# A change to a kernel

A Trainium2 kernel in Tile. Each change is traced through the code before it is run; then its result is given, and at the end why.

## The inputs

From the reference program:

~~~python
kernel_name = 'mk_prb_d1_jaxref_r8_73d949'
_drawn_inputs = setup_inputs
def setup_inputs(seed: int=0):
    np.random.seed(seed)
    _w = jnp.asarray
    def _L0_attn_setup():
        import jax, jax.numpy as jnp
        import numpy as np
        from math import sqrt
        ROPE_BASE = 6000.0
        def _rope_tables(seq_len, rope_dim, dtype):
            inv_freq = 1.0 / ROPE_BASE ** (jnp.arange(0, rope_dim, 2, dtype=jnp.float32) / rope_dim)
            t = jnp.arange(seq_len, dtype=jnp.float32)
            freqs = jnp.outer(t, inv_freq)
            emb = jnp.concatenate([freqs, freqs], axis=-1)
            return (jnp.cos(emb).astype(dtype), jnp.sin(emb).astype(dtype))
        def _rotate_half(x):
            x1, x2 = jnp.split(x, 2, axis=-1)
            return jnp.concatenate([-x2, x1], axis=-1)
        key = jax.random.key(seed)
        k1, k2, k3 = jax.random.split(key, 3)
        B, S, D = (2, 256, 128)
        H, DK = (16, 64)
        x = jax.random.normal(k1, (B, S, D), dtype=jnp.float32)
        W_qkv = jax.random.normal(k2, (3, H, DK, D), dtype=jnp.float32) * 0.02
        W_o = jax.random.normal(k3, (D, H * DK), dtype=jnp.float32) * 0.02
        return {'x': x, 'W_qkv': W_qkv, 'W_o': W_o}
    _L0_attn_in = _L0_attn_setup()
    def _L0_ffn_setup():
        import jax, jax.numpy as jnp
        import numpy as np
        TOP_K = 2
        key = jax.random.key(seed)
        ks = jax.random.split(key, 5)
        B, T, D, F, E = (2, 256, 128, 512, 8)
        x = jax.random.normal(ks[0], (B, T, D), dtype=jnp.float32)
        router_w = jax.random.normal(ks[1], (D, E + 1), dtype=jnp.float32) * 0.02
        router_b = jax.random.normal(ks[2], (E + 1,), dtype=jnp.float32) * 0.02
        w1 = jax.random.normal(ks[3], (E, D, F), dtype=jnp.float32) * 0.02
        w2 = jax.random.normal(ks[4], (E, F, D), dtype=jnp.float32) * 0.02
        return {'x': x, 'router_w': router_w, 'router_b': router_b, 'w1': w1, 'w2': w2}
    _L0_ffn_in = _L0_ffn_setup()
    _d = {'L0_attn_x': _L0_attn_in['x'], 'L0_attn_W_qkv': _L0_attn_in['W_qkv'], 'L0_attn_W_o': _L0_attn_in['W_o'], 'L0_ffn_router_w': _L0_ffn_in['router_w'], 'L0_ffn_router_b': _L0_ffn_in['router_b'], 'L0_ffn_w1': _L0_ffn_in['w1'], 'L0_ffn_w2': _L0_ffn_in['w2']}
    _x0 = _d['L0_attn_x']
    _d['L0_attn_x'] = jax.random.normal(jax.random.fold_in(jax.random.key(seed), 1), (32, 256, 128), dtype=_x0.dtype)
    del _x0
    return _d
def setup_inputs(seed=0):
    import zlib
    import numpy as np
    out = dict(_drawn_inputs(seed))
    spreads = {}
    factors = {'L0_ffn_router_b': 4.64,
     'L0_ffn_w1': 5.693,
     'L0_ffn_w2': 5.602,
     'L0_attn_W_qkv': 2.808,
     'L0_attn_W_o': 2.831}
    for name, (base, spread) in spreads.items():
        noise = np.random.default_rng([zlib.crc32(name.encode()), seed]).standard_normal(out[name].shape)
        drawn = base * np.exp(spread * noise) if base else spread * noise
        out[name] = jnp.asarray(drawn.astype(out[name].dtype))
    for name, factor in factors.items():
        out[name] = (out[name] * factor).astype(out[name].dtype)
    return out
~~~

## The kernel

This version passes the check below.

~~~python
import math
from contextlib import ExitStack
import numpy as np
import concourse.bass as bass
import concourse.tile as tile
from concourse import mybir
from concourse.masks import make_identity
from concourse._compat import with_exitstack
F32 = mybir.dt.float32
F32R = mybir.dt.float32r
BF16 = mybir.dt.bfloat16
I32 = mybir.dt.int32
U32 = mybir.dt.uint32
AF = mybir.ActivationFunctionType
ALU = mybir.AluOpType
AX = mybir.AxisListType
PSUM = bass.MemoryType.PSUM
DRAM = bass.MemoryType.DRAM
P = 128
SEQ = 256
D = 128
H = 16
DK = 64
FF = 512
E = 8
E1 = 9
GT = 512
BLK = 512
BIG = 1.0e30
ROPE_BASE = 6000.0
def n_blocks(ntok):
    return 2 * ntok // BLK + E
@with_exitstack
def tile_attention_moe(
    ctx: ExitStack,
    tc: tile.TileContext,
    x: bass.AP,
    wqk: bass.AP,
    wv: bass.AP,
    wo: bass.AP,
    rw: bass.AP,
    rb: bass.AP,
    w1: bass.AP,
    w2: bass.AP,
    rope: bass.AP,
    mask: bass.AP,
    tri: bass.AP,
    iota: bass.AP,
    out: bass.AP,
):
    nc = tc.nc
    NB_, S_, D_ = x.shape
    NTOK = NB_ * S_
    NT = NTOK // P
    NG = NTOK // GT
    NBLK = n_blocks(NTOK)
    NSLOT = NBLK * BLK
    NJ = NTOK // BLK
    xf = x.rearrange("b s d -> (b s) d")
    of = out.rearrange("b s d -> (b s) d")
    def grp(ap, g):
        return ap[g * GT : (g + 1) * GT, :].rearrange("(n p) d -> p n d", p=P)
    dram = ctx.enter_context(tc.tile_pool(name="dram", bufs=1, space=DRAM))
    dr3 = ctx.enter_context(tc.tile_pool(name="dr3", bufs=3, space=DRAM))
    cp = ctx.enter_context(tc.tile_pool(name="cp", bufs=1))
    p1 = ctx.enter_context(tc.tile_pool(name="p1", bufs=1))
    p2 = ctx.enter_context(tc.tile_pool(name="p2", bufs=2))
    p3 = ctx.enter_context(tc.tile_pool(name="p3", bufs=3))
    p4 = ctx.enter_context(tc.tile_pool(name="p4", bufs=4))
    psA = ctx.enter_context(tc.tile_pool(name="psA", bufs=2, space=PSUM))
    psS = ctx.enter_context(tc.tile_pool(name="psS", bufs=2, space=PSUM))
    psT = ctx.enter_context(tc.tile_pool(name="psT", bufs=2, space=PSUM))
    psO = ctx.enter_context(tc.tile_pool(name="psO", bufs=1, space=PSUM))
    psY = ctx.enter_context(tc.tile_pool(name="psY", bufs=1, space=PSUM))
    xnd = dram.tile([NTOK, D], F32, name="xnd")
    xnt = dram.tile([NG, P, 2, GT], F32, name="xnt")
    accd = dram.tile([NTOK, D], F32, name="accd")
    xg = dram.tile([NSLOT + NTOK, D], F32, name="xg")
    yg = dram.tile([NSLOT + P, D], F32, name="yg")
    wsc = dram.tile([E * P, 4 * FF], F32, name="wsc")
    ident = cp.tile([P, P], F32, name="ident")
    make_identity(nc, ident)
    rope_sb = cp.tile([P, 2, SEQ], F32, name="rope_sb")
    nc.sync.dma_start(rope_sb, rope)
    mask_sb = cp.tile([P, 384], F32, name="mask_sb")
    nc.sync.dma_start(mask_sb, mask)
    eps = cp.tile([P, 1], F32, name="eps")
    nc.vector.memset(eps, 1e-5)
    cosb = rope_sb[:, 0:1, :].to_broadcast([P, 2, SEQ])
    sinb = rope_sb[:, 1:2, :].to_broadcast([P, 2, SEQ])
    def split(hi, lo, src):
        nc.scalar.copy(hi, src)
        nc.vector.tensor_tensor(out=lo, in0=src, in1=hi.bitcast(F32), op=ALU.subtract)
    def mm3(ps, ah, al, bh, bl, first=True, last=True):
        nc.tensor.matmul(ps, ah, bh, start=first, stop=False)
        nc.tensor.matmul(ps, ah, bl, start=False, stop=False)
        nc.tensor.matmul(ps, al, bh, start=False, stop=last)
    NQK = 2 * 2 * 4 * P
    wqk_h = cp.tile([P, NQK], F32R, name="wqk_h")
    wqk_l = cp.tile([P, NQK], F32R, name="wqk_l")
    wv_h = cp.tile([P, H * DK], F32R, name="wv_h")
    wv_l = cp.tile([P, H * DK], F32R, name="wv_l")
    wo_h = cp.tile([P, 8, P], F32R, name="wo_h")
    wo_l = cp.tile([P, 8, P], F32R, name="wo_l")
    rw_h = cp.tile([P, 16], F32R, name="rw_h")
    rw_l = cp.tile([P, 16], F32R, name="rw_l")
    def load_split(hi, lo, src, n):
        for c in range(0, n, 512):
            m = min(512, n - c)
            t = p2.tile([P, 512], F32, tag="hg", name="wtmp")
            nc.sync.dma_start(t[:, :m], src[:, c : c + m])
            split(hi[:, c : c + m], lo[:, c : c + m], t[:, :m])
    rwt = cp.tile([P, 16], F32, name="rwt")
    nc.vector.memset(rwt, 0.0)
    nc.sync.dma_start(rwt[:, :E1], rw)
    split(rw_h, rw_l, rwt)
    load_split(wqk_h, wqk_l, wqk, NQK)
    load_split(wv_h, wv_l, wv, H * DK)
    load_split(wo_h.rearrange("p a b -> p (a b)"), wo_l.rearrange("p a b -> p (a b)"), wo, H * DK)
    rbb = cp.tile([P, E1], F32, name="rbb")
    nc.sync.dma_start(rbb, rb.partition_broadcast(P))
    tri_sb = cp.tile([P, P], BF16, name="tri_sb")
    ones_sb = cp.tile([P, P], BF16, name="ones_sb")
    trit = p2.tile([P, P], F32, tag="trit", name="trit", bufs=1)
    nc.sync.dma_start(trit, tri)
    nc.vector.tensor_copy(tri_sb, trit)
    nc.vector.memset(ones_sb, 1.0)
    NIO = iota.shape[1]
    iota_sb = cp.tile([P, NIO], F32, name="iota_sb")
    nc.sync.dma_start(iota_sb, iota)
    io_e = iota_sb[:, 0:E1]
    io_blk = iota_sb[:, 16 : 16 + NBLK]
    io_thr = iota_sb[:, 16 + NBLK : 16 + NBLK + NJ]
    io_p = iota_sb[:, NIO - 1 : NIO]
    io_tri = iota_sb[:, NIO - 65 : NIO - 1]
    mean = cp.tile([P, NT], F32, name="mean")
    rstd = cp.tile([P, NT], F32, name="rstd")
    def stats(g0, g1):
        n = (g1 - g0) * 4
        mv = p1.tile([P, NT, 2], F32, tag="mv", name="mv")
        for g in range(g0, g1):
            xt = p3.tile([P, 4, D], F32, tag="xt", name="xt")
            nc.sync.dma_start(xt, grp(xf, g))
            for i in range(4):
                bs = p4.tile([P, 6], F32, tag="bs", name="bs")
                nc.vector.bn_stats(out=bs, in_=xt[:, i, :])
                nc.vector.bn_aggr(out=mv[:, g * 4 + i, :], in_=bs)
        sl = slice(g0 * 4, g1 * 4)
        nc.vector.tensor_copy(mean[:, sl], mv[:, sl, 0])
        sd = p1.tile([P, NT], F32, tag="sd", name="sd")
        nc.scalar.activation(sd[:, sl], mv[:, sl, 1], AF.Sqrt, bias=eps)
        nc.vector.reciprocal(rstd[:, sl], sd[:, sl])
    lg = cp.tile([P, NT, E1], F32, name="lg")
    def norm(g):
        xt = p3.tile([P, 4, D], F32, tag="xt", name="xt")
        nc.sync.dma_start(xt, grp(xf, g))
        xn = p2.tile([P, 4, D], F32, tag="xn", name="xn")
        for i in range(4):
            t = g * 4 + i
            nc.vector.tensor_scalar(
                out=xn[:, i, :], in0=xt[:, i, :], scalar1=mean[:, t : t + 1], scalar2=rstd[:, t : t + 1],
                op0=ALU.subtract, op1=ALU.mult,
            )
        nc.sync.dma_start(grp(xnd, g), xn)
        ps = psA.tile([P, GT], F32, tag="psA", name="ps_xt")
        for i in range(4):
            nc.tensor.transpose(ps[:, i * P : (i + 1) * P], xn[:, i, :], ident)
        hl = p2.tile([P, 2, GT], F32R, tag="xhl", name="xhl")
        split(hl[:, 0, :], hl[:, 1, :], ps)
        nc.sync.dma_start(xnt[g], hl.bitcast(F32))
        pl = psA.tile([P, 4, 128], F32, tag="psA", name="ps_lg")
        for i in range(4):
            mm3(pl[:, i, 0:16], hl[:, 0, i * P : (i + 1) * P], hl[:, 1, i * P : (i + 1) * P], rw_h, rw_l)
        nc.vector.tensor_tensor(
            out=lg[:, g * 4 : g * 4 + 4, :], in0=pl[:, :, 0:E1],
            in1=rbb.unsqueeze(1).to_broadcast([P, 4, E1]), op=ALU.add,
        )
    def proj_steps(g, hq):
        st = {}
        def load():
            hl = p2.tile([P, 2, GT], F32R, tag="xhl2", name="xhl2")
            nc.sync.dma_start(hl.bitcast(F32), xnt[g])
            st["hl"] = hl
            st["dq"] = dr3.tile([8, DK, 2, GT], F32, tag="dq", name="dq")
            st["r1"] = p2.tile([P, 2, GT], F32, tag="r1", name="r1")
            st["r2"] = p2.tile([P, 2, GT], F32, tag="r2", name="r2")
            st["n"] = p1.tile([P, 2, 2, GT], F32, tag="nn", name="nn")
        def wcols(q, k):
            c = ((q * 2 + hq) * 4 + k) * P
            return wqk_h[:, c : c + P], wqk_l[:, c : c + P]
        def rot(q):
            hl = st["hl"]
            xs = []
            for k in range(2):
                wh, wl = wcols(q, k)
                ps = psA.tile([P, 2, SEQ], F32, tag="psA", name="ps_x")
                mm3(ps, wh, wl, hl[:, 0, :], hl[:, 1, :])
                a = p2.tile([P, 2, SEQ], F32, tag=f"ma{k}", name="ma", bufs=1)
                b = p2.tile([P, 2, SEQ], F32, tag=f"mb{k}", name="mb", bufs=1)
                nc.vector.tensor_tensor(out=a, in0=ps, in1=cosb, op=ALU.mult)
                nc.vector.tensor_tensor(out=b, in0=ps, in1=sinb, op=ALU.mult)
                xs.append((a, b))
            (x1c, x1s), (x2c, x2s) = xs
            v = lambda t: t[:, q, :].rearrange("p (a b) -> p a b", a=2)
            nc.gpsimd.tensor_tensor(out=v(st["r1"]), in0=x1c, in1=x2s, op=ALU.subtract)
            nc.gpsimd.tensor_tensor(out=v(st["r2"]), in0=x2c, in1=x1s, op=ALU.add)
        def keep(q):
            hl = st["hl"]
            for k in range(2):
                wh, wl = wcols(q, 2 + k)
                ps = psA.tile([P, GT], F32, tag="psA", name="ps_n")
                mm3(ps, wh, wl, hl[:, 0, :], hl[:, 1, :])
                nc.scalar.copy(st["n"][:, k, q, :], ps)
        def bounce():
            dq = st["dq"]
            f = lambda t: t.rearrange("p a b -> p (a b)")
            dv = dq.rearrange("h r a b -> h r (a b)")
            nc.sync.dma_start(dv[:, 0:16, :], f(st["r1"]))
            nc.sync.dma_start(dv[:, 16:32, :], f(st["r2"]))
            for k in range(2):
                nc.sync.dma_start(dv[4 * k : 4 * k + 4, 32:64, :], f(st["n"][:, k]))
            qk = p2.tile([P, 4, 2, GT], F32, tag="qk", name="qk")
            src = dq.rearrange("(j w) r a b -> (w r) j a b", w=2)
            for j in range(4):
                nc.sync.dma_start(qk[:, j], src[:, j])
            st["qk"] = qk
            st["v"] = p2.tile([P, 4, 8 * DK], F32, tag="v", name="v")
        def val(i):
            hl = st["hl"]
            ps = psA.tile([P, 8 * DK], F32, tag="psA", name="ps_v")
            c = slice(hq * 8 * DK, (hq + 1) * 8 * DK)
            t = slice(i * P, (i + 1) * P)
            mm3(ps, hl[:, 0, t], hl[:, 1, t], wv_h[:, c], wv_l[:, c])
            nc.scalar.copy(st["v"][:, i, :], ps)
        steps = [
            lambda: (load(), rot(0)), lambda: rot(1), lambda: keep(0), lambda: (keep(1), bounce()),
            lambda: val(0), lambda: val(1), lambda: val(2), lambda: val(3),
        ]
        return st, steps
    ysum = {}
    def attn_steps(g, hq, st):
        def pair(j, b):
            qk, v = st["qk"], st["v"]
            if b == 0:
                st["o"] = psO.tile([P, GT], F32, tag="psO", name="ps_o")
            po = st["o"]
            t0 = b * SEQ
            s = [psS.tile([P, 384], F32, tag="psS", name="ps_s") for _ in range(2)]
            for c in range(2):
                for w in range(2):
                    r = slice(w * DK, (w + 1) * DK)
                    o = s[w][:, 0:P] if c == 0 else s[w][:, P:384]
                    nc.tensor.matmul(
                        o, qk[r, j, 0, t0 + c * P : t0 + (c + 1) * P], qk[r, j, 1, t0 : t0 + (c + 1) * P],
                        start=True, stop=True,
                    )
            nm = p4.tile([P, 4], F32, tag="nm", name="nm")
            sm = p4.tile([P, 4], F32, tag="sm", name="sm")
            rs = p4.tile([P, 4], F32, tag="rs", name="rs")
            pr = []
            for w in range(2):
                e = p4.tile([P, 384], F32, tag="pr", name="pr")
                pr.append(e)
                for c in range(2):
                    q = slice(0, P) if c == 0 else slice(P, 384)
                    k = slice(2 * w + c, 2 * w + c + 1)
                    nc.vector.tensor_tensor_reduce(
                        out=s[w][:, q], in0=s[w][:, q], in1=mask_sb[:, q], scale=-0.125, scalar=3.0e38,
                        op0=ALU.add, op1=ALU.min, accum_out=nm[:, k],
                    )
                    nc.scalar.activation(e[:, q], s[w][:, q], AF.Exp, bias=nm[:, k], scale=-1.0, accum_out=sm[:, k])
            nc.vector.reciprocal(rs, sm)
            for w in range(2):
                e = pr[w]
                for c in range(2):
                    q = slice(0, P) if c == 0 else slice(P, 384)
                    nc.vector.tensor_scalar(
                        out=e[:, q], in0=e[:, q], scalar1=rs[:, 2 * w + c : 2 * w + c + 1], scalar2=None, op0=ALU.mult
                    )
                pt = psT.tile([P, 384], F32, tag="psT", name="ps_t")
                for c in range(3):
                    nc.tensor.transpose(pt[:, c * P : (c + 1) * P], e[:, c * P : (c + 1) * P], ident)
                et = p3.tile([P, 384], F32, tag="et", name="et")
                nc.scalar.copy(et, pt)
                oo = po[w * DK : (w + 1) * DK, t0 : t0 + SEQ]
                hc = (2 * j + w) * DK
                nc.tensor.matmul(oo, v[:, 2 * b, hc : hc + DK], et[:, 0:SEQ], start=True, stop=False)
                nc.tensor.matmul(oo[:, P:], v[:, 2 * b + 1, hc : hc + DK], et[:, SEQ:], start=False, stop=True)
        def mix(j):
            po = st["o"]
            oh = p2.tile([P, GT], F32R, tag="oh", name="oh")
            ol = p2.tile([P, GT], F32R, tag="ol", name="ol")
            split(oh, ol, po)
            c = hq * 4 + j
            if c == 0:
                ysum[g] = psY.tile([P, GT], F32, tag="psY", name="ps_y")
            mm3(ysum[g], wo_h[:, c, :], wo_l[:, c, :], oh, ol, first=c == 0, last=c == 7)
            if c == 7:
                finish(g)
        steps = []
        for j in range(4):
            steps.append(lambda j=j: pair(j, 0))
            steps.append(lambda j=j: (pair(j, 1), mix(j)))
        return steps
    def finish(g):
        ys = p2.tile([P, GT], F32, tag="ys", name="ys")
        nc.scalar.copy(ys, ysum[g])
        ps = psA.tile([P, 4, P], F32, tag="psA", name="ps_at")
        for i in range(4):
            nc.tensor.transpose(ps[:, i, :], ys[:, i * P : (i + 1) * P], ident)
        xt = p3.tile([P, 4, D], F32, tag="xt", name="xt")
        nc.sync.dma_start(xt, grp(xf, g))
        nc.vector.tensor_tensor(out=xt, in0=xt, in1=ps, op=ALU.add)
        nc.sync.dma_start(grp(accd, g), xt)
    gate = cp.tile([P, NT, 2], F32, name="gate")
    gid = cp.tile([P, NT], F32, name="gid")
    slot = cp.tile([P, 2, NT], I32, name="slot")
    gslot = cp.tile([P, 2, NT], I32, name="gslot")
    bidx = cp.tile([P, NBLK], I32, name="bidx")
    def zero_fill():
        z = p1.tile([P, D], F32, tag="zz", name="zz")
        nc.vector.memset(z, 0.0)
        n = NSLOT // P
        for i in range(0, n, 8):
            nc.gpsimd.dma_start(xg[i * P : (i + 8) * P, :].rearrange("(n p) d -> p n d", p=P), z.unsqueeze(1).to_broadcast([P, 8, D]))
        nc.gpsimd.dma_start(yg[NSLOT:, :], z)
    def expert_weights():
        for e in range(E):
            t = p2.tile([P, 2, FF], F32, tag="wt", name="ewt")
            nc.sync.dma_start(t[:, 0, :], w1[e])
            nc.sync.dma_start(t[:, 1, :], w2[e])
            hl = p2.tile([P, 2, 2, FF], F32R, tag="wt", name="ehl")
            split(hl[:, 0], hl[:, 1], t)
            nc.sync.dma_start(wsc[e * P : (e + 1) * P, :], hl.bitcast(F32).rearrange("p a b c -> p (a b c)"))
    def route():
        B3 = [P, NT, E1]
        n3 = NT * E1
        big = [p2.tile([P, 4 * FF], F32, tag="wt", name="r_big") for _ in range(2)]
        view = lambda k, i: big[k][:, i * n3 : (i + 1) * n3].rearrange("p (a b) -> p a b", b=E1)
        mx = p1.tile([P, NT], F32, tag="r_a", name="r_a")
        nc.vector.tensor_reduce(out=mx, in_=lg, axis=AX.X, op=ALU.max)
        pb = view(0, 0)
        nc.vector.tensor_tensor(out=pb, in0=lg, in1=mx.unsqueeze(2).to_broadcast(B3), op=ALU.subtract)
        nc.scalar.activation(pb, pb, AF.Exp)
        sm = p1.tile([P, NT], F32, tag="r_a", name="r_s")
        nc.vector.tensor_reduce(out=sm, in_=pb, axis=AX.X, op=ALU.add)
        nc.vector.reciprocal(sm, sm)
        nc.vector.tensor_tensor(out=pb, in0=pb, in1=sm.unsqueeze(2).to_broadcast(B3), op=ALU.mult)
        tv = p2.tile([P, NT, 8], F32, tag="xb", name="r_tv")
        ti = p2.tile([P, NT, 8], U32, tag="hg", name="r_ti")
        for t in range(NT):
            nc.vector.max(out=tv[:, t, :], in_=pb[:, t, :])
            nc.vector.max_index(out=ti[:, t, :], in_max=tv[:, t, :], in_values=pb[:, t, :])
        nc.vector.tensor_copy(gate, tv[:, :, 0:2])
        ix = p1.tile([P, 2, NT], F32, tag="r_ix", name="r_ix")
        for c in range(2):
            nc.vector.tensor_copy(ix[:, c, :], ti[:, :, c])
        oh = [view(0, 1), view(0, 2)]
        for c in range(2):
            nc.vector.tensor_tensor(
                out=oh[c], in0=ix[:, c, :].unsqueeze(2).to_broadcast(B3),
                in1=io_e.unsqueeze(1).to_broadcast(B3), op=ALU.is_equal,
            )
        t0 = p1.tile([P, NT], F32, tag="r_a", name="r_t0")
        nc.vector.tensor_tensor(out=gid, in0=oh[0][:, :, E], in1=gate[:, :, 0], op=ALU.mult)
        nc.vector.tensor_tensor(out=t0, in0=oh[1][:, :, E], in1=gate[:, :, 1], op=ALU.mult)
        nc.vector.tensor_tensor(out=gid, in0=gid, in1=t0, op=ALU.add)
        m = p1.tile(B3, BF16, tag="r_m", name="r_m")
        nc.vector.tensor_tensor(out=m, in0=oh[0], in1=oh[1], op=ALU.add)
        pre = view(1, 0)
        tot = pb
        HT = min(32, NT)
        for dst, lhs in ((pre, tri_sb), (tot, ones_sb)):
            for a in range(0, NT, HT):
                ps = psA.tile([P, HT, E1], F32, tag="psA", name="ps_r")
                nc.tensor.matmul(ps, lhs, m[:, a : a + HT, :], start=True, stop=True)
                nc.vector.tensor_copy(dst[:, a : a + HT, :], ps)
        cum = [view(1, 1), view(1, 2)]
        cur, k, i = tot, 1, 0
        while k < NT:
            nxt = cum[i]
            nc.vector.tensor_copy(nxt[:, 0:k, :], cur[:, 0:k, :])
            nc.vector.tensor_tensor(out=nxt[:, k:, :], in0=cur[:, k:, :], in1=cur[:, : NT - k, :], op=ALU.add)
            cur, k, i = nxt, 2 * k, 1 - i
        nc.vector.tensor_tensor(out=pre, in0=pre, in1=cur, op=ALU.add)
        nc.vector.tensor_tensor(out=pre, in0=pre, in1=tot, op=ALU.subtract)
        cnt = cur[:, NT - 1, 0:E]
        cmp_ = p1.tile([P, E, NJ], F32, tag="r_cmp", name="r_cmp")
        nc.vector.tensor_tensor(
            out=cmp_, in0=cnt.unsqueeze(2).to_broadcast([P, E, NJ]),
            in1=io_thr.unsqueeze(1).to_broadcast([P, E, NJ]), op=ALU.is_gt,
        )
        nb = p1.tile([P, E], F32, tag="r_nb", name="r_nb")
        nc.vector.tensor_reduce(out=nb, in_=cmp_, axis=AX.X, op=ALU.add)
        c2 = p1.tile([P, E, E], F32, tag="r_c2", name="r_c2")
        nc.vector.tensor_tensor(
            out=c2, in0=nb.unsqueeze(1).to_broadcast([P, E, E]),
            in1=io_tri.rearrange("p (a b) -> p a b", a=E), op=ALU.mult,
        )
        beg = p1.tile([P, E], F32, tag="r_beg", name="r_beg")
        end = p1.tile([P, E], F32, tag="r_end", name="r_end")
        nc.vector.tensor_reduce(out=beg, in_=c2, axis=AX.X, op=ALU.add)
        nc.vector.tensor_tensor(out=end, in0=beg, in1=nb, op=ALU.add)
        base = p1.tile([P, E1], F32, tag="r_base", name="r_base")
        nc.vector.memset(base, float(NSLOT))
        nc.vector.tensor_scalar(out=base[:, 0:E], in0=beg, scalar1=float(BLK), scalar2=None, op0=ALU.mult)
        nc.vector.tensor_tensor(out=pre, in0=pre, in1=base.unsqueeze(1).to_broadcast(B3), op=ALU.add)
        for c in range(2):
            nc.vector.tensor_tensor(out=oh[c], in0=oh[c], in1=pre, op=ALU.mult)
            nc.vector.tensor_reduce(out=t0, in_=oh[c], axis=AX.X, op=ALU.add)
            nc.vector.tensor_copy(slot[:, c, :], t0)
            nc.vector.tensor_scalar(out=t0, in0=t0, scalar1=float(NSLOT), scalar2=None, op0=ALU.min)
            nc.vector.tensor_copy(gslot[:, c, :], t0)
        be = big[0][:, 3 * n3 : 3 * n3 + NBLK * E].rearrange("p (a b) -> p a b", b=E)
        nc.vector.tensor_tensor(
            out=be, in0=io_blk.unsqueeze(2).to_broadcast([P, NBLK, E]),
            in1=end.unsqueeze(1).to_broadcast([P, NBLK, E]), op=ALU.is_ge,
        )
        ej = p1.tile([P, NBLK], F32, tag="r_ej", name="r_ej")
        nc.vector.tensor_reduce(out=ej, in_=be, axis=AX.X, op=ALU.add)
        nc.vector.tensor_scalar(out=ej, in0=ej, scalar1=float(E - 1), scalar2=float(P), op0=ALU.min, op1=ALU.mult)
        nc.vector.tensor_scalar(out=ej, in0=ej, scalar1=io_p, scalar2=None, op0=ALU.add)
        nc.vector.tensor_copy(bidx, ej)
    def scatter(g):
        xn = p2.tile([P, 4, D], F32, tag="xn", name="xn")
        nc.sync.dma_start(xn, grp(xnd, g))
        for i in range(4):
            for c in range(2):
                t = g * 4 + i
                nc.gpsimd.indirect_dma_start(
                    out=xg[:, :], out_offset=bass.IndirectOffsetOnAxis(ap=slot[:, c, t : t + 1], axis=0),
                    in_=xn[:, i, :], in_offset=None,
                )
    def block(j):
        wt = p2.tile([P, 2, 2, FF], F32R, tag="wt", name="wt")
        nc.gpsimd.indirect_dma_start(
            out=wt.bitcast(F32).rearrange("p a b c -> p (a b c)"), out_offset=None, in_=wsc[:, :],
            in_offset=bass.IndirectOffsetOnAxis(ap=bidx[:, j : j + 1], axis=0),
        )
        xb = p2.tile([P, 4, D], F32, tag="xb", name="xb")
        rows = slice(j * BLK, (j + 1) * BLK)
        nc.sync.dma_start(xb, xg[rows, :].rearrange("(n p) d -> p n d", p=P))
        ps = psT.tile([P, BLK], F32, tag="psT", name="ps_xb")
        for i in range(4):
            nc.tensor.transpose(ps[:, i * P : (i + 1) * P], xb[:, i, :], ident)
        hl = p2.tile([P, 2, BLK], F32R, tag="xhl", name="xbl")
        split(hl[:, 0], hl[:, 1], ps)
        py = psY.tile([P, BLK], F32, tag="psY", name="ps_my")
        for f in range(4):
            fc = slice(f * P, (f + 1) * P)
            ph = psA.tile([P, BLK], F32, tag="psA", name="ps_h")
            mm3(ph, wt[:, 0, 0, fc], wt[:, 1, 0, fc], hl[:, 0, :], hl[:, 1, :])
            hg = p2.tile([P, BLK], F32, tag="hg", name="hg")
            nc.scalar.activation(hg, ph, AF.Gelu)
            hh = p2.tile([P, 2, BLK], F32R, tag="hh", name="hh")
            nc.vector.tensor_copy(hh[:, 0], hg)
            nc.vector.tensor_tensor(out=hh[:, 1], in0=hg, in1=hh[:, 0].bitcast(F32), op=ALU.subtract)
            mm3(py, wt[:, 0, 1, fc], wt[:, 1, 1, fc], hh[:, 0], hh[:, 1], first=f == 0, last=f == 3)
        ys = p2.tile([P, BLK], F32, tag="ys", name="mys")
        nc.scalar.copy(ys, py)
        pt = psT.tile([P, 4, P], F32, tag="psT", name="ps_yt")
        for i in range(4):
            nc.tensor.transpose(pt[:, i, :], ys[:, i * P : (i + 1) * P], ident)
        yt = p2.tile([P, 4, D], F32, tag="oh", name="yt")
        nc.scalar.copy(yt, pt)
        nc.sync.dma_start(yg[rows, :].rearrange("(n p) d -> p n d", p=P), yt)
    def combine(g):
        xn = p2.tile([P, 4, D], F32, tag="xn", name="xn")
        nc.sync.dma_start(xn, grp(xnd, g))
        ac = p3.tile([P, 4, D], F32, tag="xt", name="xt")
        nc.sync.dma_start(ac, grp(accd, g))
        yy = [p2.tile([P, 4, D], F32, tag=("xb", "hg")[c], name="yy") for c in range(2)]
        for i in range(4):
            t = g * 4 + i
            for c in range(2):
                nc.gpsimd.indirect_dma_start(
                    out=yy[c][:, i, :], out_offset=None, in_=yg[:, :],
                    in_offset=bass.IndirectOffsetOnAxis(ap=gslot[:, c, t : t + 1], axis=0),
                )
        for i in range(4):
            t = g * 4 + i
            for src, gt in ((xn, gid[:, t : t + 1]), (yy[0], gate[:, t, 0:1]), (yy[1], gate[:, t, 1:2])):
                nc.vector.scalar_tensor_tensor(
                    out=ac[:, i, :], in0=src[:, i, :], scalar=gt, in1=ac[:, i, :], op0=ALU.mult, op1=ALU.add
                )
        nc.sync.dma_start(grp(of, g), ac)
    stats(0, 1)
    norm(0)
    if NG > 1:
        stats(1, NG)
    units = [(g, hq) for g in range(NG) for hq in range(2)]
    zero_fill()
    st, steps = proj_steps(*units[0])
    for s in steps:
        s()
    expert_weights()
    extra = [lambda g=g: norm(g) for g in range(1, NG)]
    per = max(1, -(-len(extra) // max(1, (NG - 1))))
    extra += [route] + [lambda g=g: scatter(g) for g in range(NG)]
    mid = NG
    for u, (g, hq) in enumerate(units):
        if u == mid:
            while extra:
                extra.pop(0)()
            for j in range(NBLK):
                block(j)
            extra = [lambda g=g: combine(g) for g in range(NG)]
            done = 0
        for _ in range(2):
            if extra and (u < mid or done < g):
                extra.pop(0)()
                if u >= mid:
                    done += 1
        a = attn_steps(g, hq, st)
        nst, nsteps = ({}, [])
        if u + 1 < len(units):
            nst, nsteps = proj_steps(*units[u + 1])
        for i in range(8):
            a[i]()
            if i < len(nsteps):
                nsteps[i]()
        st = nst
    for f in extra:
        f()
_INS = ["x", "wqk", "wv", "wo", "rw", "rb", "w1", "w2", "rope", "mask", "tri", "iota"]
def constants(ntok):
    inv = (1.0 / np.float32(ROPE_BASE) ** (np.arange(0, 32, 2, dtype=np.float32) / np.float32(32))).astype(np.float32)
    ang = np.outer(np.arange(SEQ, dtype=np.float32), inv).astype(np.float32)
    rope = np.stack([np.cos(ang), np.sin(ang)]).astype(np.float32)
    rope = np.ascontiguousarray(np.tile(rope.transpose(2, 0, 1), (8, 1, 1)))
    dm = np.triu(np.full((P, P), -BIG, np.float32), 1)
    mask = np.concatenate([dm, np.zeros((P, P), np.float32), dm], axis=1)
    tri = np.triu(np.ones((P, P), np.float32), 1)
    nblk, nj = n_blocks(ntok), ntok // BLK
    row = np.zeros(16 + nblk + nj + 65, np.float32)
    row[:E1] = np.arange(E1)
    row[16 : 16 + nblk] = np.arange(nblk)
    row[16 + nblk : 16 + nblk + nj] = np.arange(nj) * BLK
    row[16 + nblk + nj : -1] = np.tril(np.ones((E, E), np.float32), -1).ravel()
    iota = np.tile(row, (P, 1)).astype(np.float32)
    iota[:, -1] = np.arange(P)
    return {"rope": rope, "mask": mask, "tri": tri, "iota": iota}
def layout(L0_attn_x, L0_attn_W_qkv, L0_attn_W_o, L0_ffn_router_w, L0_ffn_router_b, L0_ffn_w1, L0_ffn_w2):
    w = np.asarray(L0_attn_W_qkv)
    qk = w[:2].reshape(2, 2, 8, DK, D)
    parts = [qk[:, :, :, 0:16], qk[:, :, :, 16:32], qk[:, :, 0:4, 32:64], qk[:, :, 4:8, 32:64]]
    qk = np.stack([p.reshape(2, 2, P, D) for p in parts], axis=2)
    wqk = qk.reshape(2 * 2 * 4 * P, D).T
    wv = w[2].reshape(H * DK, D).T
    wo = np.asarray(L0_attn_W_o).T.reshape(8, P, D).transpose(1, 0, 2).reshape(P, 8 * D)
    w2 = np.asarray(L0_ffn_w2).reshape(E, 4, P, D).transpose(0, 2, 1, 3).reshape(E, P, 4 * D)
    d = {
        "x": L0_attn_x, "wqk": wqk, "wv": wv, "wo": wo, "rw": L0_ffn_router_w, "rb": L0_ffn_router_b,
        "w1": L0_ffn_w1, "w2": w2,
    }
    d = {k: np.ascontiguousarray(v) for k, v in d.items()}
    d.update(constants(L0_attn_x.shape[0] * L0_attn_x.shape[1]))
    return d
def kernel(**inputs):
    import concourse.bacc as bacc
    from concourse.bass_utils import run_bass_kernel_spmd
    data = layout(**inputs)
    nc = bacc.Bacc("TRN2", target_bir_lowering=False, num_devices=1)
    arrays, args = {}, []
    for name in _INS:
        a = data[name]
        arrays[f"in_{name}"] = a
        args.append(nc.dram_tensor(f"in_{name}", a.shape, mybir.dt.from_np(a.dtype), kind="ExternalInput").ap())
    shape = data["x"].shape
    args.append(nc.dram_tensor("out_0", shape, F32, kind="ExternalOutput").ap())
    with tile.TileContext(nc) as tc:
        tile_attention_moe(tc, *args)
    r = run_bass_kernel_spmd(nc, [arrays], core_ids=[0])
    return r.results[0]["out_0"]
~~~

## The check

Each version is built for the chip and then run in the instruction-level simulator with its race detector on. The run must end, and the outputs must be finite and agree with the reference within bounds. A version can fail by a data race, a semaphore race, a deadlock, NaN or inf, wrong values, a read of memory that it has not written, or a refusal by the build. The simulator fills memory that was never written with NaN and refuses most reads of bytes that still belong to an earlier tile. Tile gives a tile its slot at its first write; tiles of one tag take their slots in the order in which the code first writes them, while other ready work may be reordered; a deadlock over slots is found when the kernel is built. The race detector takes semaphore waits and drains, with what follows from them, as order. Queue order serves between TensorE's matmuls and transposes, except in the row-tile case below; on another engine it does not order a compute instruction's write after an earlier compute instruction's read, whatever the distance. It also counts as data races, when nothing orders them, two engines on one PSUM bank and 32-partition quadrant, reads included; two matmuls from different row tiles of one tiling mode into one bank and quadrant; and two Pool instructions in which different Q7 cores both read or both write the same 16 partitions, the cores being counted from each operand's start partition. A wait on an engine's compute instruction covers its earlier compute instructions. Most reads of SBUF or PSUM bytes last written under another tensor's name are refused, padding included.

## Change 1, to the kernel above

~~~diff
--- before.py
+++ after.py
@@ -67,6 +67,7 @@
     p2 = ctx.enter_context(tc.tile_pool(name="p2", bufs=2))
     p3 = ctx.enter_context(tc.tile_pool(name="p3", bufs=3))
     p4 = ctx.enter_context(tc.tile_pool(name="p4", bufs=4))
+    p6 = ctx.enter_context(tc.tile_pool(name="p6", bufs=6))
     psA = ctx.enter_context(tc.tile_pool(name="psA", bufs=2, space=PSUM))
     psS = ctx.enter_context(tc.tile_pool(name="psS", bufs=2, space=PSUM))
     psT = ctx.enter_context(tc.tile_pool(name="psT", bufs=2, space=PSUM))
@@ -219,10 +220,10 @@
             nc.sync.dma_start(dv[:, 16:32, :], f(st["r2"]))
             for k in range(2):
                 nc.sync.dma_start(dv[4 * k : 4 * k + 4, 32:64, :], f(st["n"][:, k]))
-            qk = p2.tile([P, 4, 2, GT], F32, tag="qk", name="qk")
+            qk = [p6.tile([P, 2, GT], F32, tag="qk", name="qk") for _ in range(4)]
             src = dq.rearrange("(j w) r a b -> (w r) j a b", w=2)
             for j in range(4):
-                nc.sync.dma_start(qk[:, j], src[:, j])
+                nc.sync.dma_start(qk[j], src[:, j])
             st["qk"] = qk
             st["v"] = p2.tile([P, 4, 8 * DK], F32, tag="v", name="v")
         def val(i):
@@ -238,70 +239,71 @@
         ]
         return st, steps
     ysum = {}
-    def attn_steps(g, hq, st):
-        def pair(j, b):
-            qk, v = st["qk"], st["v"]
-            if b == 0:
-                st["o"] = psO.tile([P, GT], F32, tag="psO", name="ps_o")
-            po = st["o"]
-            t0 = b * SEQ
-            s = [psS.tile([P, 384], F32, tag="psS", name="ps_s") for _ in range(2)]
+    class Step:
+        pass
+    def scores(p):
+        qk, t0 = p.st["qk"][p.j], p.b * SEQ
+        s = [psS.tile([P, 384], F32, tag="psS", name="ps_s") for _ in range(2)]
+        for c in range(2):
+            for w in range(2):
+                r = slice(w * DK, (w + 1) * DK)
+                o = s[w][:, 0:P] if c == 0 else s[w][:, P:384]
+                nc.tensor.matmul(
+                    o, qk[r, 0, t0 + c * P : t0 + (c + 1) * P], qk[r, 1, t0 : t0 + (c + 1) * P],
+                    start=True, stop=True,
+                )
+        nm = p4.tile([P, 4], F32, tag="nm", name="nm")
+        p.sm = p4.tile([P, 4], F32, tag="sm", name="sm")
+        p.pr = []
+        for w in range(2):
+            e = p6.tile([P, 384], F32, tag="pr", name="pr")
+            p.pr.append(e)
             for c in range(2):
-                for w in range(2):
-                    r = slice(w * DK, (w + 1) * DK)
-                    o = s[w][:, 0:P] if c == 0 else s[w][:, P:384]
-                    nc.tensor.matmul(
-                        o, qk[r, j, 0, t0 + c * P : t0 + (c + 1) * P], qk[r, j, 1, t0 : t0 + (c + 1) * P],
-                        start=True, stop=True,
-                    )
-            nm = p4.tile([P, 4], F32, tag="nm", name="nm")
-            sm = p4.tile([P, 4], F32, tag="sm", name="sm")
-            rs = p4.tile([P, 4], F32, tag="rs", name="rs")
-            pr = []
-            for w in range(2):
-                e = p4.tile([P, 384], F32, tag="pr", name="pr")
-                pr.append(e)
-                for c in range(2):
-                    q = slice(0, P) if c == 0 else slice(P, 384)
-                    k = slice(2 * w + c, 2 * w + c + 1)
-                    nc.vector.tensor_tensor_reduce(
-                        out=s[w][:, q], in0=s[w][:, q], in1=mask_sb[:, q], scale=-0.125, scalar=3.0e38,
-                        op0=ALU.add, op1=ALU.min, accum_out=nm[:, k],
-                    )
-                    nc.scalar.activation(e[:, q], s[w][:, q], AF.Exp, bias=nm[:, k], scale=-1.0, accum_out=sm[:, k])
-            nc.vector.reciprocal(rs, sm)
-            for w in range(2):
-                e = pr[w]
-                for c in range(2):
-                    q = slice(0, P) if c == 0 else slice(P, 384)
-                    nc.vector.tensor_scalar(
-                        out=e[:, q], in0=e[:, q], scalar1=rs[:, 2 * w + c : 2 * w + c + 1], scalar2=None, op0=ALU.mult
-                    )
-                pt = psT.tile([P, 384], F32, tag="psT", name="ps_t")
-                for c in range(3):
-                    nc.tensor.transpose(pt[:, c * P : (c + 1) * P], e[:, c * P : (c + 1) * P], ident)
-                et = p3.tile([P, 384], F32, tag="et", name="et")
-                nc.scalar.copy(et, pt)
-                oo = po[w * DK : (w + 1) * DK, t0 : t0 + SEQ]
-                hc = (2 * j + w) * DK
-                nc.tensor.matmul(oo, v[:, 2 * b, hc : hc + DK], et[:, 0:SEQ], start=True, stop=False)
-                nc.tensor.matmul(oo[:, P:], v[:, 2 * b + 1, hc : hc + DK], et[:, SEQ:], start=False, stop=True)
-        def mix(j):
-            po = st["o"]
+                q = slice(0, P) if c == 0 else slice(P, 384)
+                k = slice(2 * w + c, 2 * w + c + 1)
+                nc.vector.tensor_tensor_reduce(
+                    out=s[w][:, q], in0=s[w][:, q], in1=mask_sb[:, q], scale=-0.125, scalar=3.0e38,
+                    op0=ALU.add, op1=ALU.min, accum_out=nm[:, k],
+                )
+                nc.scalar.activation(e[:, q], s[w][:, q], AF.Exp, bias=nm[:, k], scale=-1.0, accum_out=p.sm[:, k])
+    def flip(p):
+        rs = p4.tile([P, 4], F32, tag="rs", name="rs")
+        nc.vector.reciprocal(rs, p.sm)
+        p.et = []
+        for w in range(2):
+            e = p.pr[w]
+            for c in range(2):
+                q = slice(0, P) if c == 0 else slice(P, 384)
+                nc.vector.tensor_scalar(
+                    out=e[:, q], in0=e[:, q], scalar1=rs[:, 2 * w + c : 2 * w + c + 1], scalar2=None, op0=ALU.mult
+                )
+            pt = psT.tile([P, 384], F32, tag="psT", name="ps_t")
+            for c in range(3):
+                nc.tensor.transpose(pt[:, c * P : (c + 1) * P], e[:, c * P : (c + 1) * P], ident)
+            et = p4.tile([P, 384], F32, tag="et", name="et")
+            nc.scalar.copy(et, pt)
+            p.et.append(et)
+    def mix_in(p):
+        st, j, b, t0 = p.st, p.j, p.b, p.b * SEQ
+        if b == 0:
+            st["o"] = psO.tile([P, GT], F32, tag="psO", name="ps_o")
+        po, v = st["o"], st["v"]
+        for w in range(2):
+            et = p.et[w]
+            oo = po[w * DK : (w + 1) * DK, t0 : t0 + SEQ]
+            hc = (2 * j + w) * DK
+            nc.tensor.matmul(oo, v[:, 2 * b, hc : hc + DK], et[:, 0:SEQ], start=True, stop=False)
+            nc.tensor.matmul(oo[:, P:], v[:, 2 * b + 1, hc : hc + DK], et[:, SEQ:], start=False, stop=True)
+        if b == 1:
             oh = p2.tile([P, GT], F32R, tag="oh", name="oh")
             ol = p2.tile([P, GT], F32R, tag="ol", name="ol")
             split(oh, ol, po)
-            c = hq * 4 + j
+            c = p.hq * 4 + j
             if c == 0:
-                ysum[g] = psY.tile([P, GT], F32, tag="psY", name="ps_y")
-            mm3(ysum[g], wo_h[:, c, :], wo_l[:, c, :], oh, ol, first=c == 0, last=c == 7)
+                ysum[p.g] = psY.tile([P, GT], F32, tag="psY", name="ps_y")
+            mm3(ysum[p.g], wo_h[:, c, :], wo_l[:, c, :], oh, ol, first=c == 0, last=c == 7)
             if c == 7:
-                finish(g)
-        steps = []
-        for j in range(4):
-            steps.append(lambda j=j: pair(j, 0))
-            steps.append(lambda j=j: (pair(j, 1), mix(j)))
-        return steps
+                finish(p.g)
     def finish(g):
         ys = p2.tile([P, GT], F32, tag="ys", name="ys")
         nc.scalar.copy(ys, ysum[g])
@@ -498,28 +500,43 @@
     per = max(1, -(-len(extra) // max(1, (NG - 1))))
     extra += [route] + [lambda g=g: scatter(g) for g in range(NG)]
     mid = NG
+    todo = []
+    sts = {0: st}
+    flow = []
     for u, (g, hq) in enumerate(units):
-        if u == mid:
-            while extra:
-                extra.pop(0)()
-            for j in range(NBLK):
-                block(j)
-            extra = [lambda g=g: combine(g) for g in range(NG)]
-            done = 0
-        for _ in range(2):
-            if extra and (u < mid or done < g):
-                extra.pop(0)()
-                if u >= mid:
-                    done += 1
-        a = attn_steps(g, hq, st)
-        nst, nsteps = ({}, [])
-        if u + 1 < len(units):
-            nst, nsteps = proj_steps(*units[u + 1])
-        for i in range(8):
-            a[i]()
-            if i < len(nsteps):
-                nsteps[i]()
-        st = nst
+        for j in range(4):
+            for b in range(2):
+                p = Step()
+                p.u, p.g, p.hq, p.j, p.b = u, g, hq, j, b
+                flow.append(p)
+    def tick(i):
+        if i < len(flow):
+            p = flow[i]
+            p.st = sts[p.u]
+            scores(p)
+        if 0 <= i - 1 < len(flow):
+            flip(flow[i - 1])
+        if 0 <= i - 2 < len(flow):
+            mix_in(flow[i - 2])
+    done = 0
+    for i in range(len(flow) + 2):
+        u, k = divmod(i, 8)
+        if k == 0 and u < len(units):
+            if u == mid:
+                while extra:
+                    extra.pop(0)()
+                for j in range(NBLK):
+                    block(j)
+                extra = [lambda g=g: combine(g) for g in range(NG)]
+            if u + 1 < len(units):
+                sts[u + 1], todo = proj_steps(*units[u + 1])
+        if k % 4 == 0 and extra and (u < mid or done < u // 2 - 1):
+            extra.pop(0)()
+            if u >= mid:
+                done += 1
+        tick(i)
+        if todo:
+            todo.pop(0)()
     for f in extra:
         f()
 _INS = ["x", "wqk", "wv", "wo", "rw", "rb", "w1", "w2", "rope", "mask", "tri", "iota"]
~~~

### Trace

1. Hunks in order.
   - Pools: a new SBUF pool `p6`, `bufs=6`.
   - `bounce`: `qk` changes from one `[P, 4, 2, GT]` tile (p2) to four `[P, 2, GT]` tiles (p6, tag "qk"), each filled by its own DMA.
   - `attn_steps` is replaced by `scores` (psS, `nm`, `sm`, `pr` in p6), `flip` (`rs`, psT, `et` now in p4) and `mix_in` (psO, `oh`/`ol`, psY, `finish`).
   - Main loop: a flat list `flow` of steps. `tick(i)` emits `scores(i)`, `flip(i-1)`, `mix_in(i-2)`, then one projection step. The MoE phase (`block(j)` for all j) is emitted at `i = 8*mid`, `k == 0`.

2. Numbers. x is (32, 256, 128), so NTOK = 8192, NG = 16, there are 32 units and `flow` has 256 entries. `mid = 16`, and NBLK = 2*8192/512 + 8 = 40. The loop runs i = 0..257.

3. SBUF space per partition. `qk` goes from 2*16384 = 32768 bytes to 6*4096 = 24576. `pr` grows by 2*1536 = 3072 and `et` by 1536. The net change is -3584 bytes, so no shortage comes from it.

4. `qk` slots. Does a unit's second set of four stall on six slots? Unit 0 takes slots 0–3. Unit 1's `bounce` is projection step 3, emitted after tick 3. Its first two tiles take the free slots. The third needs unit 0's `qk[0]`, last read by `scores(1)`, and the fourth needs `qk[1]`, last read by `scores(3)`. Both are emitted by tick 3, ahead of `bounce`, so every release precedes its request. The DMA `nc.sync.dma_start(qk[j], src[:, j])` fills all of tile j: `src[:, j]` is 128 x 2 x 512.

5. `scores` at tick 8(u+1) reads `sts[u+1]["qk"]`. Eight projection steps are popped over the eight ticks of unit u, so `bounce` and all four `val` calls have been emitted. Unit 0's steps run in full before the loop. No key is missing.

6. `pr`, `et`, `sm`, `rs` rings. `scores(i)` writes two `pr` tiles; those of i-1 are still unread and those of i-2 were read by `flip` one tick earlier, so four live tiles fit in six. `flip(i-1)` writes two `et` tiles while those of i-2 wait for `mix_in`: four live in four slots. The slots it reuses belong to i-3, whose `mix_in` was emitted in the previous tick. `sm` has one tile per step and four slots. These close.

7. `v`: unit u+1's `v` is written from k = 4. With two slots it needs unit u-1's, last read by `mix_in` at k = 1 of unit u. It is free in time.

8. `psO` has one slot. `mix_in` with b = 0 opens it, and b = 1 ends with `split(oh, ol, po)`, one tick later. The next b = 0 comes after that. Closed.

9. `psY` has one slot and two users: `ysum[p.g]`, opened at c = 0 and last read by `nc.scalar.copy(ys, ysum[g])` in `finish`, and `py` in `block`. Is `ysum` closed when the blocks are emitted? Unit 15 is g = 7, hq = 1, covering flow entries 120..127. At the end of tick 127 the emitted work is `scores(127)`, `flip(126)` and `mix_in(125)`. Entry 126 is j = 3, b = 0; entry 127 is j = 3, b = 1, whose `mix_in` does c = 7 and calls `finish(7)`. At i = 128, before `tick(128)`, `if u == mid:` emits all 40 blocks. `flip(127)` and `mix_in(126)` follow in tick 128, and `mix_in(127)` in tick 129. So `ysum[7]`, opened in unit 14, still holds the only psY slot when block 0 asks for it. In the former code the last `mix(3)` of unit 15 preceded the blocks.

10. Can the scheduler simply run the tail of unit 15 ahead of block 0's `py`? Its first matmul waits for the release of `ysum[7]`, and other ready work may be reordered, so the question is whether the tail itself needs anything behind the blocks. `flip(127)` takes `pt = psT.tile(...)`, tag "psT". Each block takes two tiles of that same tag, `ps_xb` and `ps_yt`, and all 80 are first written in code before `flip(127)`'s. Tiles of one tag get their slots in that order, so `flip(127)`'s `pt` must come after block 39's `ps_yt`.

11. The cycle follows. Block 0's `ps_yt` is written by a transpose of `ys`, which is copied from `py`. `py` needs the psY slot of `ysum[7]`. That slot is released after `finish(7)`, which needs `mix_in(127)`, whose matmuls read `p.et` from `flip(127)`. `flip(127)`'s `et` copies a `pt` ordered behind block 0's `ps_yt`. Nothing can break this: psY has one slot, and psT's order is fixed.

12. A second cycle goes through tag "oh": each block's `yt` uses it, and `mix_in(127)`'s `oh` comes behind all 40. `finish(7)`'s `ps_at` is likewise behind the blocks' `ps_h` in psA. Either alone suffices.

13. Remaining places. `combine(g)` is held by `done < u // 2 - 1`: at u = 16 groups up to 6 are allowed, whose `finish` has been emitted. The leftover combines come after the loop, behind `finish(15)` at i = 257. `extra` holds 15 + 1 + 16 = 32 entries, drained two per unit over 16 units. These hold.

14. Weighing: space, ring depths and data flow hold in the printed lines. The pipeline leaves two steps of unit 15 unfinished across the MoE phase, while `ysum[7]` keeps the only psY slot the blocks need, and those steps need slots ordered after the blocks. The circular wait is present on every schedule, and should be found while the kernel is built, before any value is computed. The forecast is a deadlock.

Verdict before the run: it deadlocks (chance of passing: 3 in 100).

### Result

The version deadlocked.

~~~text
DeadlockException: Deadlock detected!
Tile wt_9049 (needed by I-9052, InstDMACopy from kernel.py::438) is waiting for a slot of tag 'wt' (without tag= or offset=, a tile's tag is its name) of pool 'p2' (bufs=2); all of that tag's slots are held by wt_8903, wt_8976.
Tile xt_12370 (needed by I-12371, InstDMACopy from kernel.py::473) is waiting for a slot of tag 'xt' (without tag= or offset=, a tile's tag is its name) of pool 'p3' (bufs=3); all of that tag's slots are held by xt_11825, xt_11985, xt_12131.
Tile xhl2_12985 (needed by I-12986, InstDMACopy from kernel.py::183) is waiting for a slot of tag 'xhl2' (without tag= or offset=, a tile's tag is its name) of pool 'p2' (bufs=2); all of that tag's slots are held by xhl2_11907, xhl2_12452.
Tile pr_12015 (needed by I-12017, InstActivation from kernel.py::268) is waiting for a slot of tag 'pr' (without tag= or offset=, a tile's tag is its name) of pool 'p6' (bufs=6); all of that tag's slots are held by pr_11874, pr_11879, pr_11939, pr_11944, pr_8859, pr_8864.
Tile ps_s_12058 (needed by I-12060, InstMatmult from kernel.py::251) is waiting for a slot of tag 'psS' of pool 'psS' (bufs=2); all of that tag's slots are held by ps_s_12007, ps_s_12008.
Tile xn_12901 (needed by I-12902, InstDMACopy from kernel.py::471) is waiting for a slot of tag 'xn' (without tag= or offset=, a tile's tag is its name) of pool 'p2' (bufs=2); all of that tag's slots are held by xn_12368, xn_12662.
Tile xb_9126 (needed by I-9127, InstDMACopy from kernel.py::444) is waiting for a slot of tag 'xb' (without tag= or offset=, a tile's tag is its name) of pool 'p2' (bufs=2); all of that tag's slots are held by xb_8980, xb_9053.
Tile ps_my_8917 (needed by I-8927, InstMatmult from kernel.py::96) is waiting for a slot of tag 'psY' of pool 'psY' (bufs=1); all of that tag's slots are held by ps_y_8155.
[cut]
~~~

## Trying a fix

Steps 9 to 11 found this: `ps_my_8917`, block 0's `py`, waits for psY held by `ps_y_8155`, and `pr_8859`, `pr_8864` likely await `flip(127)`. The repair is to emit `mix_in(127)` before any block; moving only the emission point keeps the pipeline filled.

~~~diff
--- before.py
+++ after.py
@@ -522,11 +522,11 @@
     for i in range(len(flow) + 2):
         u, k = divmod(i, 8)
+        if i == 8 * mid + 2:
+            while extra:
+                extra.pop(0)()
+            for j in range(NBLK):
+                block(j)
+            extra = [lambda g=g: combine(g) for g in range(NG)]
         if k == 0 and u < len(units):
-            if u == mid:
-                while extra:
-                    extra.pop(0)()
-                for j in range(NBLK):
-                    block(j)
-                extra = [lambda g=g: combine(g) for g in range(NG)]
             if u + 1 < len(units):
                 sts[u + 1], todo = proj_steps(*units[u + 1])
~~~

Tick 129 emits `mix_in(127)` and `finish(7)`, so at i = 130 psY, psO, psT and "oh" have no unfinished user. Entries 128 and 129 keep `et` and `pr` tiles across the blocks, and unit 17 keeps `xhl2`, `r1` and `r2`; no block takes those tags. At i = 128 `extra` is empty, its 32 entries drained, so one combine chance is lost and the loop's tail serves it. A hidden second fault remains the main risk. Chance of passing: 90 in 100.

The patched version passed the check.

The run confirms the order: with the blocks emitted after tick 129 the build ends and the values agree; the patched version was not run on a chip. It cures the fault and keeps the three-stage pipeline, giving up one combine chance at `i = 128`. "the loop's tail serves it" is false: the limit `done < u // 2 - 1` lets the combines catch up in unit 20, and the tail serves `combine(15)` alone.

## Why change 1 failed

The deciding rule comes from the stated check: tiles of one tag get their slots in the order in which the code first writes them, so a tail written after the blocks cannot overtake them in a tag that both use. Before the change, `mix(3)` of unit 15, with its `finish(7)`, preceded every `block(j)`, so psY was free when the blocks asked for it.

On a chip. The build stops while the instructions are being ordered, so no program exists and nothing reaches a chip.

The trace in hindsight. The forecast was right, by the real cause; step 9 decided it, with steps 10 and 11 closing the cycle. The printed messages show the wait of step 9 for psY; no printed line shows the tail waiting in "psT", so that half of the cycle rests on the order in the code and on the pass of the patched version.

Step 12 is false in part: it counts `ps_at` in and says "Either alone suffices". `finish` runs `nc.scalar.copy(ys, ysum[g])` before `ps_at` is written, so a waiting `ps_at` does not hold psY. The `oh` cycle does stand. So does one that step 12 misses: `finish` and `block` share the tag "ys". The patched version has none of these cycles, since tick 129 emits the end of unit 15 first.

The passing run bears out steps 4 to 8 on `qk`, `et`, `v` and `psO`. Step 13's combines pass too, though with the first of them now popped at `i = 132`.

To carry over. When a loop is turned into a pipeline that finishes each step some ticks late, check at every phase inserted between its ticks which unfinished steps still hold slots that the phase must wait for, and whether their remaining tiles come after the phase's in a shared tag.
